# A change to a kernel

A Trainium2 kernel in raw Bass. Each change is traced through the code before it is run; then its result is given, and at the end why.

## The inputs

From the reference program:

~~~python
kernel_name = 'mk_prb_d4_jaxref_r8_b40d29'
~~~

The reference program's inputs, by name, type and shape:

~~~text
L0_attn_x: float32 [16, 256, 128]
L0_attn_Wq: float32 [128, 128]
L0_attn_bq: float32 [128]
L0_attn_Wk: float32 [128, 128]
L0_attn_bk: float32 [128]
L0_attn_Wv: float32 [128, 128]
L0_attn_bv: float32 [128]
L0_attn_Wo: float32 [128, 128]
L0_attn_bo: float32 [128]
L0_ffn_weight: float32 [128, 128]
L0_ffn_alpha: float32 [1]
L0_ffn_bias: float32 [128]
L1_attn_norm_scale: float32 [128]
L1_attn_wq: float32 [128, 16, 64]
L1_attn_wk: float32 [128, 16, 64]
L1_attn_wv: float32 [128, 16, 64]
L1_attn_w_out: float32 [16, 64, 128]
L1_attn_b_out: float32 [128]
L1_ffn_gate_w: float32 [128, 8]
L1_ffn_gate_b: float32 [8]
L1_ffn_w1: float32 [8, 128, 512]
L1_ffn_w3: float32 [8, 128, 512]
L1_ffn_w2: float32 [8, 512, 128]
L2_attn_w_qkv: float32 [384, 128]
L2_attn_w_out: float32 [128, 128]
L2_ffn_Wr: float32 [128, 8]
L2_ffn_br: float32 [8]
L2_ffn_ln_g: float32 [128]
L2_ffn_ln_b: float32 [128]
L2_ffn_W1: float32 [8, 128, 512]
L2_ffn_b1: float32 [8, 512]
L2_ffn_W2: float32 [8, 512, 128]
L2_ffn_b2: float32 [8, 128]
L3_attn_W_kv_down: float32 [128, 128]
L3_attn_W_k_up: float32 [128, 128]
L3_attn_W_v_up: float32 [128, 128]
L3_attn_W_q: float32 [128, 128]
L3_attn_W_q_rope: float32 [128, 32]
L3_attn_W_k_rope: float32 [128, 32]
L3_attn_W_o: float32 [128, 128]
L3_ffn_gate_w: float32 [128, 8]
L3_ffn_gate_b: float32 [8]
L3_ffn_w1: float32 [8, 128, 512]
L3_ffn_b1: float32 [8, 512]
L3_ffn_w2: float32 [8, 512, 128]
L3_ffn_b2: float32 [8, 128]
L3_ffn_ws1: float32 [128, 512]
L3_ffn_bs1: float32 [512]
L3_ffn_ws2: float32 [512, 128]
L3_ffn_bs2: float32 [128]
~~~

## The kernel

This version passes the check below. Parts that the changes do not touch are left out, as marked.

~~~python
from contextlib import ExitStack
import numpy as np
import concourse.bass as bass
from concourse import mybir
ALU = mybir.AluOpType
ACT = mybir.ActivationFunctionType
AX = mybir.AxisListType
F32 = mybir.dt.float32
BF16 = mybir.dt.bfloat16
HALF = mybir.dt.float16
I32 = mybir.dt.int32
P = 128
SEQ = 256
CHUNK = 512
TILES = CHUNK // P
TOKENS = 16 * SEQ
ALL = TOKENS // P
NCH = TOKENS // CHUNK
HEADS = 16
# ... lines 20 to 23 left out
HD1 = 64
ROPE = 32
STEPS = 16
VW = HD1 + 2
LINE = 384
# ... lines 29 to 33 left out
SCALE1 = HD1 ** -0.5
# ... lines 35 to 54 left out
        self.sem, self.per, self.base, total = sem, per, {}, 0
# ... lines 56 to 60 left out
    def wait(self, eng, stage, i, k=0):
# ... lines 62 to 92 left out
def build_program(nc, A, out):
    ctx = ExitStack()
    with ctx:
        def sb(name, shape, dt=F32):
            return ctx.enter_context(nc.sbuf_tensor(name, shape, dt))
        def bank(name):
            return ctx.enter_context(nc.psum_tensor(name, [P, CHUNK], F32))
# ... lines 100 to 108 left out
        head_rows = nc.dram_tensor("head_rows", [2, HEADS, 3, 8, CHUNK], HALF).ap()
# ... lines 110 to 112 left out
        ident = sb("ident", [P, P])
        ident16 = sb("ident16", [P, P], BF16)
        mask16 = sb("mask16", [P, P], BF16)
        before = sb("before", [P, P])
        head_pick = sb("head_pick", [P, 4])
        pick16 = sb("pick16", [E, E * P], HALF)
# ... lines 119 to 123 left out
        cos_t = sb("cos_t", [P, SEQ])
        sin_t = sb("sin_t", [P, SEQ])
# ... lines 126 to 134 left out
        b2 = sb("b2", [E, 2, 2, P], HALF)
        wm = sb("wm", [P, 2, 3, PIECES * P], HALF)
        wm2 = sb("wm2", [P, 2, 2, PIECES * P], HALF)
        experts = {1: wm, 2: wm2, 3: wm}
        region = sb("region", [P, 4096])
        w1 = wm2[:, :, 0, :]
        W1Q, W1K, W1V, W1O = 0, 1024, 2048, 3072
        w3d = region[:, 0:128]
        w3k = region[:, 128:256]
        w3v = region[:, 256:384]
        w3q = region[:, 384:512]
        w3o = region[:, 512:640]
        w3qr = region[:, 640:672]
        w3kr = region[:, 672:704]
        ws1 = region[:, 1024:1536]
        ws2 = region[:, 1536:2048].rearrange("p (n d) -> p n d", n=FB)
        bs2_row = region[0:1, 2560:2560 + P]
        rope_w = region[:, 2048:2560].rearrange("p (n r c) -> p n r c", n=4, r=4)
        stats8 = sb("stats8", [P, TILES, 8])
        stats, mv4 = stats8[:, :, 0:6], stats8[:, :, 6:8]
        mv = sb("mv", [P, ALL, 2])
        rstd = sb("rstd", [P, 4, ALL])
        sc = sb("sc", [P, 9, ALL])
        gate_w = sb("gate_w", [P, 2, ALL])
        slot_no = sb("slot_no", [P, 2, ALL], I32)
        cnt = sb("cnt", [P, 4, E])
        tile_e = sb("tile_e", [P, 2, MOST])
        tile_ei = sb("tile_ei", [1, MOST], I32)
        dest_no = sb("dest_no", [P, 4], I32)
        dest_f = sb("dest_f", [P, 4])
        xnT = sb("xnT", [P, CHUNK])
        v1 = sb("v1", [P, TILES, HEADS * HD1])
        qT = sb("qT", [P, 4, CHUNK])
        kT = sb("kT", [P, 2, CHUNK])
        tmp = sb("tmp", [P, 2, CHUNK])
        prob = sb("prob", [P, 3, CHUNK])
        probT = sb("probT", [P, 2, CHUNK])
        nmax = sb("nmax", [P, 4, 2])
        psum_row = sb("psum_row", [P, 4, 2])
        rrow = sb("rrow", [P, 4, 2])
        b1_row = sb("b1_row", [P, P])
# ... lines 176 to 181 stand in the diff
        xn = tmp[:, 0, :].rearrange("p (t d) -> p t d", t=TILES)
        w0 = qT[:, 2, :].rearrange("p (n d) -> p n d", n=4)
        w0f = kT[:, 1, 0:P]
        prob_flat = prob[:, :, :].rearrange("p a c -> p (a c)")
        tern = prob_flat[:, 0:3 * P].rearrange("p (n d) -> p n d", n=3)
        mask32 = prob_flat[:, 3 * P:4 * P]
        rows = v1[0:ROWS, 0, 0:P]
        head_sum = prob_flat[:, 4 * P:5 * P]
        blank = prob_flat[:, 5 * P:5 * P + 4 * ROW].rearrange("p (t c) -> p t c", t=4)
        pick32 = probT[0:E, :, :].rearrange("p a c -> p (a c)").rearrange("p (e d) -> p e d", e=E)
        b2_32 = oT[0:E, 1, 0:2 * P].rearrange("p (n d) -> p n d", n=2)
        w2raw = v1[:, 1, 0:4 * P].rearrange("p (n i) -> p n i", n=4)
        lg = qT[:, :, :].rearrange("p a (b t e) -> p (a b) t e", b=2, e=E)
        flat1 = v1[:, :, :].rearrange("p t c -> p (t c)")
        hids = [flat1[:, c * CHUNK:(c + 2) * CHUNK].rearrange("p (h c) -> p h c", h=2) for c in (0, 5)]
        hb = flat1[:, 2 * CHUNK:4 * CHUNK].bitcast(HALF).rearrange("p (h n c) -> p h n c", h=2, n=2)
        x32 = flat1[:, 4 * CHUNK:5 * CHUNK].rearrange("p (b c) -> p b c", b=2)
        xb = kT[:, 0, :].bitcast(HALF).rearrange("p (b n c) -> p b n c", b=2, n=2)
        xg = prob_flat[:, 0:4 * ROW].rearrange("p (b t c) -> p b t c", b=2, t=2)
        xg_b = [prob_flat[:, 2 * ROW * b:2 * ROW * (b + 1)]
                .rearrange("p (t c) -> p t c", t=2) for b in range(2)]
        y_sb = probT[:, 0, :].rearrange("p (b t d) -> p b t d", b=2, t=2)
        x16 = [a.bitcast(HALF).rearrange("p (n c) -> p n c", n=2) for a in (xnT[:, :], tmp[:, 1, :])]
        q16 = qT[:, 0:2, :].rearrange("p a c -> p (a c)").bitcast(HALF).rearrange("p (b n c) -> p b n c", b=2, n=2)
        k16 = kT[:, :, :].rearrange("p a c -> p (a c)").bitcast(HALF).rearrange("p (b n c) -> p b n c", b=2, n=2)
# ... lines 207 to 213 stand in the diff
        p16_2 = flat1[:, 4 * LINE:8 * LINE].bitcast(HALF).rearrange("p (b n c) -> p b n c", b=2, n=2)
        N_P16 = 4
        parts = flat1[:, 8 * LINE:8 * LINE + 2 * CHUNK].bitcast(HALF).rearrange("p (n c) -> p n c", n=4)
        rot = prob[:, 0:2, :]
        rotated = prob[:, 2, :]
        shared_h = flat1[:, 0:4 * CHUNK].rearrange("p (n c) -> p n c", n=4)
        cT3 = oT[:, 1, :]
        k_stack = kT[:, :, :].rearrange("p a c -> p (a c)").bitcast(HALF).rearrange("p (g c) -> p g c", g=4)
        nm_rows = xnT[0:4, 0:SEQ].bitcast(HALF).rearrange("p (b c) -> p b c", b=2)
        nm_own = nm16[:, :, :].rearrange("p b (q a h) -> p b a q h", a=2, h=2)
        o_tok, oT2 = tmp[:, 1, :], tmp[:, 0, :]
        kept = {}
        for layer, free in ((2, wm), (3, wm2)):
            far = free[:, 0, :, :].rearrange("p n c -> p (n c)")
            near = free[:, 1, :, :].rearrange("p n c -> p (n c)")
            n_v = TILES * 2 * HEADS * VW2
            kept[layer] = {
                "xT": far[:, 0:2 * ALL * P].bitcast(F32).rearrange("p (i c) -> p i c", i=NCH),
                "v": [near[:, b * n_v:(b + 1) * n_v].rearrange("p (t n h c) -> p t n h c", t=TILES, n=2, h=HEADS)
                      for b in range(2)],
                "q": [near[:, 2 * n_v + b * CHUNK:2 * n_v + (b + 1) * CHUNK] for b in range(2)],
                "k": [near[:, 2 * n_v + (2 + b) * CHUNK:2 * n_v + (3 + b) * CHUNK] for b in range(2)],
                "p": [p16_2[:, b, :, :] for b in range(2)]
                + [near[:, at:at + 4 * LINE].rearrange("p (n c) -> p n c", n=2)
                   for at in (2 * n_v + 4 * CHUNK, 2 * n_v + 4 * CHUNK + 4 * LINE)]}
        def stack4(a):
            return a.rearrange("p (j c) -> p j c", j=4)
        far_stacks = load2[:, :].bitcast(HALF)
        near_stacks = qT[:, :, :].rearrange("p a c -> p (a c)").bitcast(HALF)
        tail_stack = stack4(region[:, 3072:4096].bitcast(HALF))
        head_q = {2: [stack4(near_stacks[:, 0:2048]), stack4(near_stacks[:, 2048:4096]), tail_stack,
                      stack4(prob_flat[:, 0:1024].bitcast(HALF))],
                  3: [stack4(far_stacks[:, 0:2048]), stack4(far_stacks[:, 4096:6144]), stack4(near_stacks[:, 0:2048]),
                      stack4(kT[:, :, :].rearrange("p a c -> p (a c)").bitcast(HALF))]}
# ... lines 248 to 252 left out
        mo = [bank("mo0"), bank("mo1")]
        pt = bank("pt")
        ob = bank("ob")
        duo = ctx.enter_context(nc.psum_tensor("duo", [P, 2, CHUNK], F32))
        trio = [mo[0], mo[1], pt]
        sco = [duo[:, 0, :], duo[:, 1, :]]
        shared_up_bank = [mo[0], mo[1], ob, sco[0]]
# ... lines 260 to 305 left out
        k_made = event("k_made", A1=8)
# ... lines 307 to 309 left out
        v_ones = sem("v_ones")
        v_ones2 = sem("v_ones2")
        max_full = event("max_full", A=2 * STEPS)
        diag_made = event("diag_made", A1=STEPS)
# ... lines 314 to 407 left out
        CONSTS = [(ident[:, :], "ident"), (mask32, "causal"), (head_sum, "head_sum"),
# ... lines 409 to 415 left out
        def _(sp):
# ... lines 417 to 432 left out
            for n, name in enumerate(("L1_ffn_gate_b", "L2_ffn_br", "L3_ffn_gate_b")):
                load(rb[:, n, :], A[name].rearrange("(a p) -> a p", a=1).broadcast_to([P, E]), const_in)
# ... lines 435 to 439 left out
            load(alpha, A["L0_ffn_alpha"].rearrange("(a p) -> a p", a=1).broadcast_to([P, 1]), att_in[0])
# ... lines 441 to 450 left out
            load(region[:, W1Q:W1Q + 1024], A["L1_attn_wq"].rearrange("d h e -> d (h e)"), att_in[1])
            load(region[:, W1K:W1K + 1024], A["L1_attn_wk"].rearrange("d h e -> d (h e)"), att_in[1])
            load(region[:, W1V:W1V + 1024], A["L1_attn_wv"].rearrange("d h e -> d (h e)"), att_in[1])
            load(region[:, W1O:W1O + 1024].rearrange("p (j d) -> p j d", j=8), A["L1_attn_w_out"].rearrange("h e d -> (h e) d").rearrange("(j p) d -> p j d", p=P), att_in[1])
            load(b1_row[0:1, :], A["L1_attn_b_out"].rearrange("(a p) -> a p", a=1), att_in[1])
            sp.wait_ge(const_in, 16 * N_CONST)
            for l in TOP:
                dst = slot_rows[l].rearrange("(t p) c -> p t c", p=P)
                for t in range(4):
                    n = len(range(t, SLOT_TILES[l] * SLOTS // P, 4))
                    sp.dma_start(dst[:, t:SLOT_TILES[l] * SLOTS // P:4, :],
                                 blank[:, t:t + 1, :].broadcast_to([P, n, ROW])).then_inc(blank_sent, 16)
            def feed_attention(layer):
# ... lines 464 to 470 left out
                def put_rows(n, kind):
# ... lines 472 to 475 left out
                    for b, plane in enumerate(planes[kind]):
                        sp.dma_start(head_rows[kind][:, b, :, :], parts[:, plane, :]).then_inc(rows_put[kind], 16)
                def load_heads(n, g, kind):
                    if n:
                        s_full.wait(sp, stage, n - 1, 8 * g + 7)
                    if layer == 3:
                        proj_read_v.wait(sp, stage, n, rope_made[kind])
                        sp.dma_start((head_q[3], head_k3)[kind][g][0:HEAD0, :, :],
                                     rope[kind][0:HEAD0, :].rearrange("p (o c) -> p o c", o=1)
                                     .broadcast_to([HEAD0, 4, CHUNK])).then_inc(stack_in[g], 16)
                    sp.wait_ge(rows_put[kind], put_count(layer, n + 1))
                    own = head_rows[kind][4 * g:4 * g + 4]
                    if layer == 3:
                        sp.dma_start((head_q[3], head_k3)[kind][g][HEAD0:HEAD0 + OWN_ROWS, :, :],
                                     own.rearrange("j b e c -> (b e) j c")).then_inc(stack_in[g], 16)
                    elif kind:
                        sp.dma_start(k_stack[0:4 * OWN_ROWS, g, :], own.rearrange("j b e c -> (j b e) c"))\
                            .then_inc(stack_in[g], 16)
                    else:
                        for j in range(4):
                            sp.dma_start(head_q[2][g][OWN_ROWS * j:OWN_ROWS * (j + 1), j, :],
                                         own[j].rearrange("b e c -> (b e) c")).then_inc(stack_in[g], 16)
                def send_rows(i, e):
                    g, b = e // 2, e % 2
                    nm_turned.wait(sp, stage, i, e)
                    own = slice(SEQ * b, SEQ * (b + 1))
                    row = MAX_ROW[layer]
                    sp.dma_start(head_q[layer][g][row:row + 1, :, own], nm_rows[:, b, :]).then_inc(nm_in[b], 16)
# ... lines 504 to 532 left out
            def feed_experts(layer):
                sp.wait_ge(rows_sent[layer], 16 * ALL * TOP[layer])
                stage_closed(sp, f"A{layer}")
                def step(s, half, b, first):
# ... lines 537 to 542 left out
            def feed_combine(layer):
# ... lines 544 to 546 left out
                def step(c, half, b, first):
                    if not first:
                        x_made.wait(sp, f"C{layer}", c - 2)
                    for j in range(TOP[layer]):
                        sp.dma_start(qT[:, 2 * b + j, :].rearrange("p (t d) -> p t d", t=TILES),
                                     results[layer][bass.ds(c * CHUNK + TOKENS * j, CHUNK), :]
# ... lines 553 to 578 left out
        def _(pool):
            pool.memset(pow_half[:, :], -0.5).then_inc(setup_g, 1)
            pool.wait_ge(setup_g, 1)
            def norms(layer):
# ... lines 583 to 590 left out
                link(pool.tensor_scalar(rstd[:, 0, :], mv[:, :, 1], LN_EPS, None, ALU.add))
                last = pool.tensor_tensor(rstd[:, 1, :], rstd[:, 0, :], pow_half[:, :], ALU.pow)
                if layer in (1, 2):
                    link(last)
                    link(pool.tensor_tensor(rstd[:, 2, :], rstd[:, 1, :], rstd[:, 1, :], ALU.mult))
                    link(pool.tensor_tensor(rstd[:, 0, :], rstd[:, 2, :], mv[:, :, 1], ALU.mult))
                    link(pool.tensor_scalar(rstd[:, 2, :], rstd[:, 0, :], RMS_EPS if layer == 1 else LN_EPS,
                                            None, ALU.add))
                    link(pool.tensor_tensor(rstd[:, 0, :], rstd[:, 2, :], pow_half[:, :], ALU.pow))
                    last = pool.tensor_tensor(rstd[:, 3, :], rstd[:, 1, :], rstd[:, 0, :], ALU.mult)
# ... lines 601 to 606 left out
            def attention(layer):
# ... lines 608 to 621 left out
                for i in range(NCH):
                    for p in range(STEPS):
                        if layer == 1:
                            if p + 1 < STEPS or i < NCH - 1:
                                step1(diag_made, pool, i, p + 1)
# ... lines 627 to 635 left out
            def send_results(layer):
                def step(s, half, b, first):
# ... lines 638 to 666 left out
        def _(act):
# ... lines 668 to 676 left out
            copy(w2t[:, :, :], mo[0][:, :].rearrange("p (n i) -> p n i", n=4)).then_inc(setup_a, 1)
# ... lines 678 to 707 left out
            copy(w1[:, 0, :], region[:, :]).then_inc(w1_high, 1)
# ... lines 709 to 741 left out
            def experts_act(layer):
# ... lines 743 to 763 left out
                def step(s, half, b, first):
# ... lines 765 to 768 left out
                    for h in range(2):
# ... lines 770 to 784 left out
                        if h == 0:
                            if not (start or (isinstance(s, int) and s == 1)):
                                y_sent_before(act, b, half)
# ... lines 788 to 804 left out
                def y_sent_before(eng, b, half):
                    results_sent(eng, layer, b, half - 1)
# ... lines 807 to 815 left out
            def attention(layer):
# ... lines 817 to 848 left out
                def exps(i, p, h):
# ... lines 850 to 853 left out
                    own = slice(LINE * h, LINE * (h + 1))
                    act.activation(p32_2[:, p % 2, own], src, ACT.Exp)
                    act.activation(kept[layer]["p"][p % N_P16][:, 0, own], src, ACT.Exp).then_inc(p_high.sem, 1)
# ... lines 857 to 899 left out
            def v_evac(i, j):
                v_full.wait(act, "A1", i, j)
                copy(v16[:, j % 2, :, 0, :, 0:HD1], misc[:, :].rearrange("p (t h c) -> p t h c", t=TILES, h=2))\
                    .then_inc(v_high.sem, 1)
            def exps(i, p, h):
                s_full.wait(act, "A1", i, 2 * p + h)
                step1(p_low, act, i, 2 * (p - 1) + h)
                act.activation(p32[:, h, :], mo[h][:, :], ACT.Exp)
                act.activation(p16[:, p % 2, h, 0, :], mo[h][:, :], ACT.Exp).then_inc(p_high.sem, 1)
# ... lines 909 to 960 left out
        def _(pe):
            def mm(dst, lhsT, rhs, start, stop):
                return pe.matmul(dst, lhsT, rhs, start=start, stop=stop)
            def mm3(dst, left, right, start, stop):
                mm(dst, left(0), right(0), start, False)
                mm(dst, left(1), right(0), False, False)
                return mm(dst, left(0), right(1), False, stop)
            pe.wait_ge(const_in, 16 * N_CONST)
            pe.transpose(misc[:, 0:ROWS], rows[:, :], ident[0:ROWS, 0:ROWS]).then_inc(setup_pe, 1)
            pe.wait_ge(setup_a, 2)
            pe.wait_ge(setup_v, 1)
            mm(misc[:, 0:1], ones[:, :], tsum[:, 0:1], True, True).then_inc(setup_pe, 1)
            pe.wait_ge(att_in[0], 16 * N_ATT[0])
            for n in range(4):
                ins = pe.transpose(mo[0][:, n * P:(n + 1) * P], w2raw[:, n, :], ident[:, :])
            ins.then_inc(setup_pe, 1)
            pe.wait_ge(setup_v, 6)
            pe.transpose(misc[:, 0:P], tern[:, 2, :], ident[:, :]).then_inc(setup_pe, 1)
# ... lines 979 to 983 left out
            def turn_x(stage, i, dst=misc):
                xn_made.wait(pe, stage, i, 3)
                for t in range(TILES):
                    ins = pe.transpose(dst[:, t * P:(t + 1) * P], xn[:, t, :], ident[:, :])
                ins.then_inc(xn_turned.sem, 1)
            def finish(stage, i):
                yT_made.wait(pe, stage, i, 0)
                for t in range(TILES):
                    ins = pe.transpose(misc[:, t * P:(t + 1) * P], yT[:, t * P:(t + 1) * P], ident[:, :])
                ins.then_inc(y_turned.sem, 1)
            def shared_up(c, n):
                if c:
                    sh_act.wait(pe, "S3", c - 1, n)
                mm(shared_up_bank[n][:, :], ws1[:, n * P:(n + 1) * P], turned_rows_of(3, c), True, True)\
                    .then_inc(sh_up.sem, 1)
            def shared_down(c, n):
                dst = shared_out[c % 2]
                if n == 0:
                    if c >= 2:
                        sh_added.wait(pe, "S3", c - 2)
                    for t in range(TILES):
                        mm(dst[:, P * t:P * (t + 1)], ones[0:1, :], bs2_row, t == 0, False)
                sh_act.wait(pe, "S3", c, n)
                for t in range(TILES):
                    ins = mm(dst[:, P * t:P * (t + 1)], shared_h[:, n, P * t:P * (t + 1)], ws2[:, n, :], False,
                             n == FB - 1 and t == TILES - 1)
                ins.then_inc(sh_down.sem, 1)
            def router(layer):
# ... lines 1012 to 1021 left out
                def turn_chunk(i, first):
# ... lines 1023 to 1025 left out
                    for t in range(TILES):
                        ins = pe.transpose(pt[:, t * P:(t + 1) * P], xn[:, t, :], ident[:, :])
                    ins.then_inc(xn_turned.sem, 1)
                def logits(i):
                    xT_made.wait(pe, stage, i)
                    for t in range(TILES):
                        ins = mm(misc[:, bass.ds(i * (TILES * E) + t * E, E)], tile_of(layer, i, t),
# ... lines 1033 to 1048 left out
                mm(misc[:, 0:ALL * E], before[:, :], chosen, True, True)
                mm(misc[:, ALL * E:2 * ALL * E], ones[:, :], chosen, True, True).then_inc(ranks_full.sem, 1)
# ... lines 1051 to 1059 left out
            def experts_pe(layer):
# ... lines 1061 to 1066 left out
                def turn_rows(s, b, half, start):
                    pe.wait_ge(xg_in[b], half * 16 + 16 * (1 + parity_tiles(layer, b)))
                    if not start:
                        xl_made.wait(pe, stage, s - 2, xl_last)
                    for t in range(2):
                        ins = pe.transpose(pt[:, SLOTS * b + P * t:SLOTS * b + P * (t + 1)], xg_b[b][:, t, 0:P],
                                           ident[:, :])
                    ins.then_inc(xg_turned.sem, 1)
                def up(s, b, h, e, start):
                    if h == 0:
                        xl_made.wait(pe, stage, s, xl_last)
                    for n, bank_, full in ((0, sco[h], up_full), (1, mo[h], gate_full))[:2 if layer == 1 else 1]:
# ... lines 1079 to 1089 left out
                def down(s, b, h, e, start):
# ... lines 1091 to 1094 left out
                    for t in range(2):
                        y = dst[:, P * t:P * (t + 1)]
                        if h == 0 and layer > 1:
                            for hl in range(2):
                                mm(y, pick16[:, bass.ds(e * P, P)], b2[:, layer - 2, hl, :], t == 0 and hl == 0, False)
# ... lines 1100 to 1108 left out
                def step(s, half, b, e_before, e, load_next):
# ... lines 1110 to 1112 left out
                    for h in range(2):
# ... lines 1114 to 1118 left out
                        if h == 0 and not end:
                            turn_rows(s + 1, 1 - b, half + b, start)
                    return e_next
                def run(s, half, count):
                    e_before, e = None if isinstance(s, int) and s == 0 else expert(s - 1), expert(s)
                    for k in range(count):
                        e_before, e = e, step(s + k, half + k // 2, k % 2, e_before, e, k < count - 1)
# ... lines 1126 to 1134 left out
            def attention(layer):
# ... lines 1136 to 1141 left out
                def project(dst, w, src):
                    mm(dst[:, :], w, src, True, True).then_inc(proj_full.sem, 1)
                def rope(dst, n, src):
                    project(dst, rope_w[:, n, :, :].rearrange("p r c -> p (r c)"), src)
                def values(i, dst, w, src):
                    for t in range(TILES):
                        ins = mm(dst[:, t * P:(t + 1) * P], src(t), w, t == 0, t == TILES - 1)
# ... lines 1149 to 1187 left out
                def twice(a):
                    return a.rearrange("p (o c) -> p o c", o=1).broadcast_to([P, 2, P])
# ... lines 1190 to 1192 left out
                nm_bank = [misc[0:4, 0:P], misc[0:4, P:SEQ]] if layer == 2 else                     [duo[0:4, 0, LINE:CHUNK], duo[0:4, 1, LINE:CHUNK]]
                def turn_maxima(i, e):
# ... lines 1195 to 1197 left out
                    for qt in range(2):
                        ins = mm(nm_bank[qt], nm16[:, e % 2, 4 * qt:4 * qt + 4], ident_h[:, :], True, True)
                    ins.then_inc(nm_full.sem, 1)
                def maxima(i, p):
# ... lines 1202 to 1207 left out
                    q0, k0 = SEQ * b, SEQ * b
                    for qt in range(2):
                        for h in range(2):
                            q, k = rows_of(g, jj, h, MAX_ROW[layer])
                            mm(duo[:, h, P * qt:P + SEQ * qt], q[:, q0 + P * qt:q0 + P * qt + P], k[:, k0:k0 + P + P * qt],
                               qt == 0, False)
                    for h in range(2):
                        mm(own_tiles(duo[:, h, 0:LINE]), ident16[:, :], twice(mask16[:, :]), False, True)\
                            .then_inc(max_full.sem, 1)
                def scores(i, p):
# ... lines 1218 to 1220 left out
                    q0, k0 = SEQ * b, SEQ * b
                    for kt in range(2):
                        for h in range(2):
# ... lines 1224 to 1227 left out
                            mm(trio[u % 3][:, SEQ * kt:SEQ + P * kt], k[:, k0 + P * kt:k0 + P * kt + P],
                               q[:, q0 + P * kt:q0 + SEQ], kt == 0, False)
                    for h in range(2):
                        mm(own_tiles(trio[(2 * p + h) % 3][:, 0:LINE]), mask16[:, :], twice(ident16[:, :]), False, True)\
                            .then_inc(s_full.sem, 1)
                def average(i, parity, p):
# ... lines 1234 to 1237 left out
                    for h in range(2):
                        for qt in range(2):
                            at = SLOT * (8 * h + 4 * jj + 2 * b + qt)
                            for kt in range(qt + 1):
                                for pl, vl in ((0, 0), (1, 0), (0, 1)):
                                    c = LINE * h + P * (qt + kt)
                                    ins = mm(ob[:, at:at + SLOT], after["p"][p % N_P16][:, pl, c:c + P],
# ... lines 1245 to 1247 left out
                def turn_o(i):
# ... lines 1249 to 1253 left out
                    for t in range(TILES):
                        ins = pe.transpose(acc[:, t * P:(t + 1) * P], o_tok[:, t * P:(t + 1) * P], ident[:, :])
                    ins.then_inc(o_turned.sem, 1)
                def out_proj(i):
# ... lines 1258 to 1260 left out
                    for t in range(TILES):
                        ins = mm(acc[:, P * t:P * (t + 1)], oT2[:, P * t:P * (t + 1)], w2t[:, 3, :] if layer == 2 else w3o,
# ... lines 1263 to 1282 left out
                        if more:
                            prepare(i + 1, p)
                    if not more:
                        average(i, parity, STEPS - 2)
                        average(i, parity, STEPS - 1)
                        turn_o(i)
                        out_proj(i)
                for p in PREPARE:
                    prepare(0, p)
                for p in range(-LEAD[layer], 0):
                    at = rows_ahead(layer, p, True)
                    if at:
                        turn_maxima(*at)
                    maxima(*ahead(layer, p, True))
                for i in range(NCH):
                    chunk(i, i % 2, i < NCH - 1)
            with pe.Fori(0, NCH) as i:
                turn_x("L0", i)
                xT_made.wait(pe, "L0", i, 0)
                for n, dst in enumerate((sco[0], sco[1], pt)):
                    mm(dst[:, :], w0[:, n, :], xnT[:, :], True, True).then_inc(proj_full.sem, 1)
                mm(acc[:, :], w0f, xnT[:, :], True, False)
                proj_read_a.wait(pe, "L0", i, 3)
                mm(ob[:, :], head_sum, qT[:, 1, :], True, True).then_inc(proj_full.sem, 1)
                proj_read_v.wait(pe, "L0", i, 1)
                mm(acc[:, :], w0[:, 3, :], oT[:, 0, :], False, True).then_inc(acc_full.sem, 1)
                finish("L0", i)
            pe.sem_inc(done["pe"], 1)
            router(1)
# ... lines 1312 to 1318 stand in the diff
                    ins = pe.transpose(ob[:, t * P:(t + 1) * P], xn[:, t, :], ident[:, :])
                ins.then_inc(xn_turned.sem, 1)
            def q_proj(i, j, parity):
                if j == 0:
                    xT_low.wait(pe, "A1", i)
                step1(v_made, pe, i, j - 1)
                mm3(misc[:, :], w1_block(W1Q, j), lambda hl: x16[parity][:, hl, :], True, True).then_inc(q_full.sem, 1)
            def k_proj(i, j, parity):
                step1(oT_made, pe, i, j - 3)
                mm3(ob[:, :], w1_block(W1K, j), lambda hl: x16[parity][:, hl, :], True, True).then_inc(k_full.sem, 1)
            def v_proj(i, j, parity):
                q_made.wait(pe, "A1", i, j)
                for t in range(TILES):
                    ins = mm3(misc[:, t * P:(t + 1) * P], lambda hl: x16[parity][:, hl, t * P:(t + 1) * P],
                              w1_block(W1V, j), t == 0, t == TILES - 1)
                ins.then_inc(v_full.sem, 1)
            def head_rows(h):
                return slice(HD1 * h, HD1 * (h + 1))
            def maxima(i, p):
                j, b = p // 2, p % 2
                if b == 0:
                    q_high.wait(pe, "A1", i, j)
                    k_high.wait(pe, "A1", i, j)
                for qt in range(2):
                    for h in range(2):
                        step1(nmax_made, pe, i, 2 * (p - 1) + h)
                        r, q0 = head_rows(h), SEQ * b + P * qt
                        ins = mm(sco[h][:, SEQ * qt:SEQ * (qt + 1)], q16[r, j % 2, 0, q0:q0 + P],
                                 k16[r, j % 2, 0, SEQ * b:SEQ * (b + 1)], True, True)
                        if qt:
                            ins.then_inc(max_full.sem, 1)
            def scores(i, p):
                j, b = p // 2, p % 2
                diag_made.wait(pe, "A1", i, p)
                if b == 0:
                    q_made.wait(pe, "A1", i, j)
# ... lines 1355 to 1362 stand in the diff
                            r, k0 = head_rows(h), SEQ * b + P * kt
                            end = ql == 1 and kt == 1
                            ins = mm(mo[h][:, SEQ * kt:SEQ * (kt + 1)], k16[r, j % 2, kl, k0:k0 + P],
                                     q16[r, j % 2, ql, SEQ * b:SEQ * (b + 1)], False, end)
                            if end:
                                ins.then_inc(s_full.sem, 1)
            def average(i, p):
                j, b = p // 2, p % 2
                if b == 0:
                    v_made.wait(pe, "A1", i, j)
                step1(o_made, pe, i, p - 1)
                for h in range(2):
                    p_low.wait(pe, "A1", i, 2 * p + h)
                    for qt in range(2):
                        at = (2 * h + qt) * VW
                        for kt in range(2):
                            for pl, vl in ((0, 0), (1, 0), (0, 1)):
                                k0 = SEQ * kt + P * qt
                                ins = mm(pt[:, at:at + HD1 + 1], p16[:, p % 2, h, pl, k0:k0 + P],
                                         v16[:, j % 2, 2 * b + kt, vl, h, 0:HD1 + 1],
                                         (h, qt, kt, pl, vl) == (0, 0, 0, 0, 0), (h, qt, kt, vl) == (1, 1, 1, 1))
                ins.then_inc(av_full.sem, 1)
            def turn_o(i, j):
                o_made.wait(pe, "A1", i, 2 * j + 1)
                step1(k_made, pe, i, j + 2) if not (isinstance(i, int) and i == NCH - 1 and j + 2 >= 8) else None
                for t in range(TILES):
                    ins = pe.transpose(ob[:, t * P:(t + 1) * P], o_tok1[:, j % 2, t, :], ident[:, :])
                ins.then_inc(o_turned.sem, 1)
            def out_proj(i, j):
                oT_made.wait(pe, "A1", i, j)
                if j == 0:
                    step1(x_made, pe, i, -1)
                    for t in range(TILES):
                        mm(acc[:, P * t:P * (t + 1)], ones[0:1, :], b1_row[0:1, :], t == 0, False)
                for t in range(TILES):
                    ins = mm(acc[:, P * t:P * (t + 1)], oT[:, j % 2, P * t:P * (t + 1)],
                             region[:, W1O + P * j:W1O + P * (j + 1)], False, j == 7 and t == TILES - 1)
# ... lines 1400 to 1465 left out
        def _(dve):
# ... lines 1467 to 1469 left out
            dve.tensor_scalar(tsum[:, 2:3], tsum[:, 1:2], 0.7 / (P * P), None, ALU.mult).then_inc(setup_v, 1)
            dve.tensor_scalar(tsum[:, 3:4], tsum[:, 1:2], -0.7 / (P * P), None, ALU.mult).then_inc(setup_v, 1)
            dve.wait_ge(setup_v, 3)
            dve.tensor_scalar(tern[:, 1, :], tern[:, 0, :], tsum[:, 3:4], alpha, ALU.is_lt, ALU.mult)\
                .then_inc(setup_v, 1)
            dve.tensor_scalar(tern[:, 2, :], tern[:, 0, :], tsum[:, 2:3], alpha, ALU.is_gt, ALU.mult)\
# ... lines 1476 to 1478 left out
            dve.tensor_tensor(bias0[:, :], cols[:, COL["L0_attn_bo"]:COL["L0_attn_bo"] + 1],
                              cols[:, COL["L0_ffn_bias"]:COL["L0_ffn_bias"] + 1], ALU.add).then_inc(setup_v, 1)
            dve.tensor_copy(ident16[:, :], ident[:, :]).then_inc(setup_v, 1)
# ... lines 1482 to 1506 left out
            def normalise(stage, i, dst, slot, k):
                for t in range(TILES):
                    tile = i * TILES + t
                    dve.tensor_scalar(dst(tile, t), x[:, bass.ds(tile, 1), :].rearrange("p a d -> p (a d)"),
                                      mv[:, bass.ds(tile, 1), 0:1].rearrange("p a d -> p (a d)"),
                                      rstd[:, slot, bass.ds(tile, 1)],
                                      ALU.subtract, ALU.mult).then_inc(xn_made.sem, 1)
# ... lines 1514 to 1517 left out
            def finish(stage, i):
                y_turned.wait(dve, stage, i, 0)
                dst = x[:, bass.ds(i * TILES, TILES), :]
                dve.tensor_tensor(dst, dst, misc[:, :].rearrange("p (t d) -> p t d", t=TILES), ALU.add)\
                    .then_inc(x_made.sem, 1)
            def along(a, n=ALL, m=E):
                return a.rearrange("p (t o) -> p t o", o=1).broadcast_to([P, n, m])
            def across(a, n=ALL, m=E):
                return a.rearrange("p (o e) -> p o e", o=1).broadcast_to([P, n, m])
            def best(ch, src, onehot, top, first, rank):
                ch.link(dve.tensor_reduce(top, src, AX.X, ALU.max))
                ch.link(dve.tensor_tensor(first, src, along(top), ALU.is_equal))
                ch.link(dve.tensor_tensor(first, first, across(rank_w[:, :]), ALU.mult))
                ch.link(dve.tensor_reduce(rank, first, AX.X, ALU.max))
                ch.link(dve.tensor_tensor(onehot, first, along(rank), ALU.is_equal))
            def add_shared(c):
                sh_down.wait(dve, "S3", c, FB - 1)
                dst = x[:, TILES * c:TILES * (c + 1), :]
                dve.tensor_tensor(dst, dst, shared_out[c % 2][:, :].rearrange("p (t d) -> p t d", t=TILES), ALU.add)\
                    .then_inc(sh_added.sem, 1)
            def router(layer):
# ... lines 1539 to 1551 left out
                dve.tensor_tensor(lg[:, 0, :, :], misc[:, 0:ALL * E].rearrange("p (t e) -> p t e", t=ALL),
                                  across(rb[:, layer - 1, :]), ALU.add).then_inc(lg_made.sem, 1)
# ... lines 1554 to 1558 left out
                if layer == 2:
                    ch.last(dve.tensor_tensor(lg[:, 3, :, :], lg[:, 0, :, :], along(sc[:, 0, :]), ALU.subtract))
                    route_exp.wait(dve, "T2", 0)
                    ch.link(dve.tensor_reduce(sc[:, 1, :], lg[:, 4, :, :], AX.X, ALU.add))
                    ch.link(dve.reciprocal(gate_w[:, 0, :], sc[:, 1, :]))
                    chosen = lg[:, 1, :, :]
                else:
                    ch.link(dve.scalar_tensor_tensor(out=lg[:, 3, :, :], in0=lg[:, 1, :, :], scalar=-BIG,
                                                     in1=lg[:, 0, :, :], op0=ALU.mult, op1=ALU.add))
                    best(ch, lg[:, 3, :, :], lg[:, 4, :, :], sc[:, 1, :], lg[:, 2, :, :], sc[:, 8, :])
                    ch.last(dve.tensor_tensor(sc[:, 2, :], sc[:, 1, :], sc[:, 0, :], ALU.subtract))
                    ch.link(dve.tensor_tensor(lg[:, 5, :, :], lg[:, 1, :, :], lg[:, 4, :, :], ALU.add))
                    route_exp.wait(dve, f"T{layer}", 0)
                    ch.link(dve.tensor_scalar(sc[:, 4, :], sc[:, 3, :], 1.0, 2.0 if layer == 1 else 1.0,
                                              ALU.add, ALU.mult))
                    ch.link(dve.reciprocal(gate_w[:, 0, :], sc[:, 4, :]))
                    ch.link(dve.tensor_tensor(gate_w[:, 1, :], gate_w[:, 0, :], sc[:, 3, :], ALU.mult))
# ... lines 1576 to 1583 left out
                while reach < ALL:
                    ch.last(dve.tensor_copy(b[:, 0:reach, :], a[:, 0:reach, :]))
                    ch.link(dve.tensor_tensor(b[:, reach:ALL, :], a[:, reach:ALL, :], a[:, 0:ALL - reach, :], ALU.add))
# ... lines 1587 to 1594 left out
                ch.link(dve.tensor_reduce(cnt[:, 1, :], cmp, AX.X, ALU.add))
                pair = small[:, 0:E * E].rearrange("p (e f) -> p e f", e=E)
                ch.link(dve.tensor_tensor(pair, across(cnt[:, 1, :], E), before_e[:, :, :], ALU.mult))
                ch.link(dve.tensor_reduce(cnt[:, 2, :], pair, AX.X, ALU.add))
                ch.link(dve.tensor_tensor(cnt[:, 3, :], cnt[:, 2, :], cnt[:, 1, :], ALU.add))
                at = lg[:, 7, :, :]
                ch.link(dve.tensor_tensor(at, a, tile_sum, ALU.subtract))
                ch.link(dve.tensor_tensor(at, at, in_tile, ALU.add))
                ch.link(dve.scalar_tensor_tensor(out=at, in0=across(cnt[:, 2, :]), scalar=float(SLOTS), in1=at,
                                                 op0=ALU.mult, op1=ALU.add))
                for j in range(TOP[layer]):
                    ch.link(dve.tensor_tensor(lg[:, 0, :, :], lg[:, (1, 4)[j], :, :], at, ALU.mult))
                    ch.link(dve.tensor_reduce(sc[:, 2, :], lg[:, 0, :, :], AX.X, ALU.add))
# ... lines 1608 to 1613 left out
                ch.link(dve.tensor_reduce(tile_e[:, 0, 0:n_tiles], big, AX.X, ALU.add))
                ch.link(dve.tensor_scalar(tile_e[:, 0, 0:n_tiles], tile_e[:, 0, 0:n_tiles], float(E - 1), None, ALU.min))
                ch.last(dve.tensor_scalar(tile_e[:, 1, 0:n_tiles], tile_e[:, 0, 0:n_tiles], -1.0, float(E),
                                          ALU.mult, ALU.add))
# ... lines 1618 to 1623 left out
            def experts_dve(layer):
# ... lines 1625 to 1640 left out
                def gate(s, h, hid=hids[0]):
# ... lines 1642 to 1644 left out
                    dve.scalar_tensor_tensor(out=hid[:, h, :], in0=hids[1][:, h, :], scalar=1.0, in1=sco[h][:, :],
                                             op0=ALU.add, op1=ALU.mult).then_inc(gated.sem, 1)
                    gated.wait(dve, stage, s, 2 * h)
                    gate_full.wait(dve, stage, s, h)
                    dve.tensor_tensor(hid[:, h, :], hid[:, h, :], mo[h][:, :], ALU.mult).then_inc(gated.sem, 1)
                def place(s, b):
                    f = dest_f[:, 2 * b:2 * b + 2]
                    dve.tensor_scalar(f, xg_b[b][:, :, FIRST_COL], tile_e[:, 1, bass.ds(s, 1)], float(TOKENS),
                                      ALU.not_equal, ALU.mult).then_inc(dest_f_made.sem, 1)
                    dest_f_made.wait(dve, stage, s, 0)
                    dve.tensor_tensor(f, f, xg_b[b][:, :, ID_COL], ALU.add).then_inc(dest_f_made.sem, 1)
# ... lines 1656 to 1662 left out
                place(0, 0)
                def step(s, half, b, first):
                    end = isinstance(s, int) and s == last
                    start = isinstance(s, int) and s == 0
                    for h in range(2):
# ... lines 1668 to 1679 left out
                        if h == 0:
                            if not end:
                                rows_low(s + 1, 1 - b, start)
                            if not start:
                                place_int(s - 1, 1 - b, half - 1 + b)
                                dest_made.wait(dve, stage, s - 1)
                            if not end:
                                place(s + 1, 1 - b)
# ... lines 1688 to 1693 left out
            def combine(layer):
# ... lines 1695 to 1697 left out
                def step(c, half, b, first):
                    dve.wait_ge(yc_in[b], half * (16 * TOP[layer]) + (16 * TOP[layer] + before_layer))
                    for j in range(TOP[layer]):
                        for t in range(TILES):
                            tile = c * TILES + t
                            xt = x[:, bass.ds(tile, 1), :].rearrange("p a d -> p (a d)")
                            last = dve.scalar_tensor_tensor(out=xt, in0=qT[:, 2 * b + j, t * P:(t + 1) * P],
                                                            scalar=gate_w[:, j, bass.ds(tile, 1)], in1=xt,
                                                            op0=ALU.mult, op1=ALU.add)
# ... lines 1707 to 1726 left out
            def attention(layer):
# ... lines 1728 to 1754 left out
                def low(i, n, src, by):
                    proj_read_a.wait(dve, stage, i, proj_read_a.per[stage] - 2 + n // 2)
                    take(dve.scalar_tensor_tensor(out=parts[:, n + 1, :], in0=src[:, :], scalar=by,
                                                  in1=parts[:, n, :], op0=ALU.mult, op1=ALU.subtract))
                def both(a):
                    return a.rearrange("p (b c) -> p b c", b=2)
                def times(i, n, src, full, by):
                    proj_full.wait(dve, stage, i, full)
                    table = (cos_t, sin_t)[n]
                    take(dve.scalar_tensor_tensor(
                        out=both(rot[:, n, :]), in0=both(src[:, :]), scalar=by,
                        in1=table[:, :].rearrange("p (b c) -> p b c", b=1).broadcast_to([P, 2, SEQ]),
                        op0=ALU.mult, op1=ALU.mult))
                def rotated_parts(i, first, dst, low_rows):
                    proj_read_v.wait(dve, stage, i, first - 1)
                    take(dve.tensor_tensor(rotated, rot[:, 0, :], rot[:, 1, :], ALU.add))
# ... lines 1771 to 1809 left out
                def turn_rows(i, e):
# ... lines 1811 to 1814 left out
                    src = misc[0:4, 0:SEQ].rearrange("p (q c) -> p q c", q=2) if layer == 2 else duo[0:4, :, LINE:CHUNK]
# ... lines 1816 to 1822 left out
                def scale_o(i, g):
# ... lines 1824 to 1827 left out
                    place = o_tok.rearrange("p (t g j h d) -> p t g j h d", t=TILES, g=4, j=2, h=2)
                    for h in range(2):
                        ins = dve.tensor_tensor(
                            place[:, :, g, :, h, :], got[:, h, :, 0:8].rearrange("p (j t) d -> p t j d", j=2),
                            r16[:, h, :].rearrange("p (j t o) -> p t j o", j=2, o=1).broadcast_to([P, TILES, 2, 8]),
                            ALU.mult)
                    ins.then_inc(o_made.sem, 1)
                def add(event, made, i, k):
                    event.wait(dve, stage, i, k)
                    dst = x[:, bass.ds(i * TILES, TILES), :]
                    dve.tensor_tensor(dst, dst, acc[:, :].rearrange("p (t d) -> p t d", t=TILES), ALU.add)\
                        .then_inc(made.sem, 1)
                def chunk(i, parity, more):
                    begun = not (isinstance(i, int) and i == 0)
                    for p in range(STEPS):
# ... lines 1843 to 1852 left out
                        if p == (9 if layer == 2 else 3) and begun:
                            add(acc_full, x_made, i - 1, 0)
                        if more:
                            prepare(i + 1, 1 - parity, p)
                    if not more:
                        scale_o(i, 3)
                        add(acc_full, x_made, i, 0)
                for p in PREPARE:
                    prepare(0, 0, p)
                for p in range(-LEAD[layer], 0):
                    at = rows_ahead(layer, p, True)
                    if at:
                        turn_rows(*at)
                    maxima(*ahead(layer, p, True))
                chunks1(dve, chunk)
            dve.wait_ge(x_in, 16 * NCH)
            with dve.Fori(0, NCH) as i:
                measure("N0", i)
            dve.wait_ge(rstd_made, 1)
            with dve.Fori(0, NCH) as i:
                normalise("L0", i, to_xn, 1, 0)
                proj_read_a.wait(dve, "L0", i, 1)
                dve.tensor_tensor(qT[:, 0, :], oT[:, 0, :], yT, ALU.add).then_inc(proj_read_v.sem, 1)
                proj_full.wait(dve, "L0", i, 3)
                dve.tensor_tensor(oT[:, 0, :], kT[:, 0, :], ob[:, :], ALU.mult).then_inc(proj_read_v.sem, 1)
                finish("L0", i)
                x_made.wait(dve, "L0", i)
                measure("L0", i)
            dve.sem_inc(done["dve"], 1)
            split(1)
            dve.wait_ge(w1_high, 1)
            dve.tensor_tensor(w1[:, 1, :], region[:, :], w1[:, 0, :], ALU.subtract).then_inc(w1_low, 1)
            dve.wait_ge(w1_low, 1)
            dve.memset(v16[:, :, :, 0, :, HD1:HD1 + 1], 1.0).then_inc(v_ones, 1)
# ... lines 1887 to 1892 stand in the diff
                col = COL["L1_attn_norm_scale"]
                dve.scalar_tensor_tensor(out=x16[parity][:, 1, :], in0=ob[:, :], scalar=cols[:, col:col + 1],
                                         in1=x16[parity][:, 0, :], op0=ALU.mult, op1=ALU.subtract)\
                    .then_inc(xT_low.sem, 1)
            def q_low(i, j):
                q_high.wait(dve, "A1", i, j)
                dve.scalar_tensor_tensor(out=q16[:, j % 2, 1, :], in0=misc[:, :], scalar=SCALE1,
                                         in1=q16[:, j % 2, 0, :], op0=ALU.mult, op1=ALU.subtract)\
                    .then_inc(q_made.sem, 1)
            def k_low(i, j):
                k_high.wait(dve, "A1", i, j)
                dve.tensor_tensor(k16[:, j % 2, 1, :], ob[:, :], k16[:, j % 2, 0, :], ALU.subtract)\
                    .then_inc(k_made.sem, 1)
            def v_low(i, j):
                v_high.wait(dve, "A1", i, j)
                dve.tensor_tensor(v16[:, j % 2, :, 1, :, 0:HD1], misc[:, :].rearrange("p (t h c) -> p t h c", t=TILES, h=2),
                                  v16[:, j % 2, :, 0, :, 0:HD1], ALU.subtract).then_inc(v_made.sem, 1)
            def maxima(i, p):
                for h in range(2):
                    max_full.wait(dve, "A1", i, 2 * p + h)
# ... lines 1913 to 1923 stand in the diff
                got = pt[:, 0:4 * VW].rearrange("p (g c) -> p g c", g=4)
                rr = rrow[:, :, :].rearrange("p a c -> p (a c)")[:, 4 * b:4 * b + 4]
                dve.reciprocal(rr, got[:, :, HD1]).then_inc(rrow_made.sem, 1)
                rrow_made.wait(dve, "A1", i, p)
                dve.tensor_tensor(o_tok1[:, j % 2, 2 * b:2 * b + 2, :].rearrange("p q (h c) -> p h q c", h=2),
                                  got[:, :, 0:HD1].rearrange("p (h q) c -> p h q c", h=2),
                                  rr.rearrange("p (h q o) -> p h q o", h=2, o=1).broadcast_to([P, 2, 2, HD1]), ALU.mult)\
                    .then_inc(o_made.sem, 1)
            def add_out(i):
                acc_full.wait(dve, "A1", i)
                dst = x[:, bass.ds(i * TILES, TILES), :]
                dve.tensor_tensor(dst, dst, acc[:, :].rearrange("p (t d) -> p t d", t=TILES), ALU.add)\
                    .then_inc(x_made.sem, 1)
            def chunk(i, parity, more):
                begun = not (isinstance(i, int) and i == 0)
                for p in range(STEPS if more else STEPS + 1):
                    if p < STEPS:
                        if p + 1 < STEPS:
                            maxima(i, p + 1)
                        elif more:
                            maxima(i + 1, 0)
                    if p >= 1:
                        scale_o(i, p - 1)
                    elif begun:
                        scale_o(i - 1, STEPS - 1)
                    j = p // 2 + 1
                    if p < STEPS and (j < 8 or more):
                        if p % 2 == 0:
                            q_low(i + j // 8, j % 8)
# ... lines 1953 to 1995 left out
def constants():
# ... lines 1997 to 2000 left out
    freqs = np.outer(inv_freq, np.arange(SEQ, dtype=f32)).astype(f32)
    sign = np.where(p % ROPE < ROPE // 2, -1.0, 1.0).astype(f32)
    own = (head[:, None] == np.arange(4)[None, :]).astype(f32)
    return {
        "ident": np.eye(P, dtype=f32),
        "causal": np.where(p[None, :] <= p[:, None], 0.0, -1e30).astype(f32),
        "head_sum": (p[:, None] // 8 == p[None, :] // 8).astype(f32),
        "head_pick": own,
        "expert_pick": np.repeat(np.eye(E, dtype=f32)[:, :, None], P, axis=2),
        "rank_w": np.broadcast_to(np.arange(E, 0, -1, dtype=f32), (P, E)).copy(),
        "before": np.triu(np.ones((P, P), f32), 1),
        "before_e": np.broadcast_to(np.tril(np.ones((E, E), f32), -1), (P, E, E)).copy(),
        "multiples": np.broadcast_to(np.arange(0, TOKENS, SLOTS, dtype=f32), (P, TOKENS // SLOTS)).copy(),
        "tile_no": np.broadcast_to(np.arange(MOST, dtype=f32), (P, MOST)).copy(),
# ... lines 2015 to 2036 left out
~~~

## The check

Each version is built for the chip and then run in the instruction-level simulator with its race detector on. The run must end, and the outputs must be finite and agree with the reference within bounds. A version can fail by a data race, a semaphore race, a deadlock, NaN or inf, wrong values, a read of memory that it has not written, or a refusal by the build. The simulator fills memory that was never written with NaN and refuses most reads of bytes that still belong to an earlier tile.

## Change 1, to the kernel above

~~~diff
--- before.py
+++ after.py
@@ -176,6 +176,7 @@
         sixteen16 = sb("sixteen16", [P, P], HALF)
         r16 = sb("r16", [P, 2, 8])
         ident_h = sb("ident_h", [P, P], HALF)
+        ident_64 = sb("ident_64", [P, HD1])
         nm16 = sb("nm16", [P, 2, 8], HALF)
         oT = sb("oT", [P, 2, CHUNK])
         yT = tmp[:, 1, :]
@@ -207,7 +208,7 @@
         p32 = flat1[:, 0:2 * CHUNK].rearrange("p (h c) -> p h c", h=2)
         p16 = flat1[:, 2 * CHUNK:6 * CHUNK].bitcast(HALF).rearrange("p (b h n c) -> p b h n c", b=2, h=2, n=2)
         o_tok1 = flat1[:, 6 * CHUNK:8 * CHUNK].rearrange("p (b t c) -> p b t c", b=2, t=TILES)
-        diag16 = region[:, 0:CHUNK].bitcast(HALF).rearrange("p (b h c) -> p b h c", b=2, h=2)
+        diag16 = region[:, 0:SEQ].bitcast(HALF).rearrange("p (b q s c) -> p b q s c", b=2, q=2, s=2)
         v16 = region[:, CHUNK:CHUNK + 16 * VW].bitcast(HALF)\
             .rearrange("p (b t n h c) -> p b t n h c", b=2, t=TILES, n=2, h=2)
         p32_2 = flat1[:, 0:4 * LINE].rearrange("p (b c) -> p b c", b=2)
@@ -1312,7 +1313,7 @@
             pe.wait_ge(w1_low, 1)
             def w1_block(offset, j):
                 return lambda hl: w1[:, hl, offset + j * P:offset + (j + 1) * P]
-            pe.wait_ge(v_ones, 4)
+            pe.wait_ge(v_ones, 5)
             def turn_x1(i):
                 xn_made.wait(pe, "A1", i, 3)
                 for t in range(TILES):
@@ -1355,8 +1356,10 @@
                     k_made.wait(pe, "A1", i, j)
                 for h in range(2):
                     step1(p_high, pe, i, 2 * (p - 1) + h)
-                    mm(mo[h][:, :].rearrange("p (a c) -> p a c", a=2), sixteen16[:, :],
-                       diag16[:, p % 2, h, :].rearrange("p (a c) -> p a c", a=1).broadcast_to([P, 2, SEQ]), True, False)
+                    r = head_rows(h)
+                    mm(mo[h][:, :].rearrange("p (a c) -> p a c", a=2), sixteen16[r, :],
+                       diag16[r, p % 2, :, :, :].rearrange("p (a q) s c -> p a (q s c)", a=1)
+                       .broadcast_to([HD1, 2, SEQ]), True, False)
                 for kl, ql in ((0, 0), (1, 0), (0, 1)):
                     for kt in range(2):
                         for h in range(2):
@@ -1887,6 +1890,8 @@
             dve.memset(v16[:, :, :, 1, :, HD1:HD1 + 1], 0.0).then_inc(v_ones, 1)
             dve.memset(sixteen16[:, :], 16.0).then_inc(v_ones, 1)
             dve.tensor_copy(ident_h[:, :], ident[:, :]).then_inc(v_ones, 1)
+            dve.tensor_tensor(ident_64[:, :], ident[:, 0:HD1], ident[:, HD1:P], ALU.add).then_inc(v_ones, 1)
+            dve.wait_ge(v_ones, 5)
             router(1)
             def x_low(i, parity):
                 xT_made.wait(dve, "A1", i)
@@ -1913,11 +1918,16 @@
                     dve.tensor_reduce(nmax[:, 2 * (p % 2) + h, :], sco[h][:, :].rearrange("p (q k) -> p q k", q=2),
                                       AX.X, ALU.max, negate=True).then_inc(nmax_made.sem, 1)
                 nmax_made.wait(dve, "A1", i, 2 * p + 1)
-                dve.scalar_tensor_tensor(
-                    out=diag16[:, p % 2, :, :].rearrange("p h (q c) -> p (h q) c", q=2),
-                    in0=ident[:, :].rearrange("p (o c) -> p o c", o=1).broadcast_to([P, 4, P]), scalar=1.0 / 16,
-                    in1=nmax[:, 2 * (p % 2):2 * (p % 2) + 2, :].rearrange("p h (q o) -> p (h q) o", o=1)
-                    .broadcast_to([P, 4, P]), op0=ALU.mult, op1=ALU.mult).then_inc(diag_made.sem, 1)
+                for h in range(2):
+                    for half in range(2):
+                        own = slice(HD1 * half, HD1 * (half + 1))
+                        ins = dve.scalar_tensor_tensor(
+                            out=diag16[HD1 * h:HD1 * (h + 1), p % 2, :, half, :],
+                            in0=ident_64[own, :].rearrange("p (o c) -> p o c", o=1).broadcast_to([HD1, 2, HD1]),
+                            scalar=1.0 / 16,
+                            in1=nmax[own, 2 * (p % 2) + h, :].rearrange("p (q o) -> p q o", o=1)
+                            .broadcast_to([HD1, 2, HD1]), op0=ALU.mult, op1=ALU.mult)
+                ins.then_inc(diag_made.sem, 1)
             def scale_o(i, p):
                 j, b = p // 2, p % 2
                 av_full.wait(dve, "A1", i, p)
~~~

### Trace

1. The hunks in order.
- Hunk 1 adds the SBUF tensor `ident_64`, [128, 64] fp32.
- Hunk 2 shrinks `diag16` from `region[:, 0:512]` to `region[:, 0:256]`, with layout (b, q, s, c) in place of (b, h, c).
- Hunk 3 raises the PE wait on `v_ones` from 4 to 5.
- Hunk 4 makes the opening matmul of `scores` contract over 64 partitions `r = head_rows(h)` of `sixteen16` and `diag16`, into banks `mo[0]`, `mo[1]`.
- Hunk 5 adds a DVE add that writes `ident_64`, a fifth increment of `v_ones`, and a DVE wait for 5.
- Hunk 6 replaces one `scalar_tensor_tensor` on 128 partitions with four on 64 partitions; only the last increments `diag_made`.

2. Space and shape. `ident_64` costs 256 bytes per partition; the total cannot be formed, as several allocations are left out. `region[:, 0:SEQ]` is 256 fp32, so 512 halves, and c = 512 / 8 = 64. One b slot is 256 halves: b = 0 takes bytes 0 to 511, b = 1 bytes 512 to 1023. `v16` starts at fp32 column 512, byte 2048, beyond both.

3. `v_ones`. The DVE increments: memset of 1.0, memset of 0.0, memset of `sixteen16`, copy to `ident_h`, and now the add. That makes 5, matching `pe.wait_ge(v_ones, 5)` and `dve.wait_ge(v_ones, 5)`. Both waits ask for the full count, so no subset of increments meets them. Other waits on `v_ones` may stand in lines left out. The DVE wait puts the write of `ident_64` before its first read in `maxima`. `ident` arrives under `const_in` and the DVE already copied from it to `ident16` earlier in its stream.

4. Value of `ident_64`. Row p is `ident[p, 0:64] + ident[p, 64:128]`, so element (p, c) is 1 where c = p mod 64. Both inputs start at partition 0 and all 128 rows are written.

5. The four writes for p = 0 (b = 0, `nmax` slots 0 and 1):
- h 0, half 0: out partitions 0 to 63, s = 0; inputs 0 to 63, slot 0.
- h 0, half 1: out 0 to 63, s = 1; inputs 64 to 127, slot 0.
- h 1, half 0: out 64 to 127, s = 0; inputs 0 to 63, slot 1.
- h 1, half 1: out 64 to 127, s = 1; inputs 64 to 127, slot 1.
For p = 7 and p = 15, b = 1 and the slots are 2 and 3. Each out is [64, 2, 64], as are both broadcast inputs. Together the four cover every partition, q and s of the slot, with disjoint bytes.

6. Legality of those operands. The Trainium skill, "VectorE: DVE Perf Modes", states that the back end refuses a `scalar_tensor_tensor` whose SBUF inputs start on different partitions, and that such a pair in different quadrants is what exposes the hang. Here `in0=ident_64[own, :]` and `in1=nmax[own, ...]` share `own`, and the scalar is an immediate. The output starts in another quadrant on two of the four; the same page's model of held instructions takes the output's start quadrant apart from the inputs', so this shift is a form the engine has. The starts are 0 and 64 and each range is a whole half.

7. Does the bias land on the right column? `diag16[64h + r, b, q, s, c]` = (r == c) / 16 × `nmax[64s + r, 2b + h, q]`. The matmul sums 16 × that over r, giving at column 128q + 64s + c the value `nmax[64s + c, 2b + h, q]`. `nmax` partition n, index q, is the negated maximum of query 128q + n, from `sco[h][:, SEQ*qt:...]`. So column 128q + n gets its own query's value, as the score matmul's rhs `q16[r, ..., SEQ*b:SEQ*(b+1)]` needs. The half rounding of nmax / 16 is that of the old line. `"p (a q) s c -> p a (q s c)"` merges contiguous strides 128, 64, 1 into 256, and the broadcast to [64, 2, 256] gives 512 columns, one bank.

8. Matmul operands and banks. `sixteen16[r, :]` is [64, 128], and lhsT and rhs both start at 64h; out is 128 partitions. Do two row tiles meet in one bank? The Trainium skill, "PSUM — Partial Sum Buffer", warns that TensorE writes from different row tiles into one bank collide. Bank `mo[0]` now receives the opening matmul on rows 0 to 63 and the score matmuls with `r = head_rows(0)`; `mo[1]` receives only rows 64 to 127. Each bank has one row tile within `scores`. `start=True` clears the bank's bits, the matmul writes all 512 columns on four quadrants, and the six following matmuls per bank add onto set bits.

9. Reuse of `mo[h]` across trips. `step1(p_high, pe, i, 2*(p-1)+h)` still precedes the opening matmul; `p_high` is raised by the second Exp that reads `mo[h]`. For p = 1, h = 1 it waits on index 1. The body of `step1` is left out.

10. Read of `diag16` after write. `diag_made.wait(pe, "A1", i, p)` is met by the fourth write only. The PSUM page cited in step 8 gives the VectorE queue as strict FIFO, and the increment is attached to the last engine instruction, behind the three earlier ones. The count stays one per p, matching `A1=STEPS`, so the GpSimd wait `step1(diag_made, pool, i, p + 1)` keeps its numbers.

11. Overwrite of slot b at p + 2. All four writes stand after `nmax_made.wait(dve, "A1", i, 2*p+1)`, which follows `max_full.wait`. The DVE writes for p + 2 thus follow PE `maxima(p + 2)`. That PE `scores(p)` is issued before it depends on the PE loop in lines 1400 to 1465, left out. In the DVE loop, `maxima(i, p + 2)` runs on trip p + 1, before `scale_o(i, p)`, so the guard is the PE order, and the diff moves neither side.

12. Reuse of `nmax`. The reduce for p + 2 overwrites slots the four instructions of p read. Between them lie the reduces of p + 1 and the wait on `nmax_made` index 2(p + 1) + 1, raised by later DVE instructions, which closes it. No wait was removed with the old block.

13. Weighing. No printed line shows a fault. The riskiest new access is the partition-shifted write, inputs at 64 to out at 0 and the reverse, with its read by the 64-row matmul; the shared `own` slice keeps the inputs legal and `diag_made.wait(pe, "A1", i, p)` orders the read. The remaining risk is a build refusal of the shift or a race report on the three writes without their own increment. The forecast is a pass.

Verdict before the run: it passes the check (chance of passing: 85 in 100).

### Result

The version passed the check. It also gave the right result on a Trainium2 chip.

## Why change 1 passed

A near version failed with a data race:

~~~text
PsumBankConflict: PSUM bank conflict (core 0): PE WRITE(mo0) and the earlier PE WRITE(mo0) both use PSUM bank 2, partitions 0-31, and nothing orders them: the earlier instruction is PE instruction #212 and engine PE is only synchronized with PE instructions through #211. PSUM collision: two Tensor Engine matmuls from different row tiles (stationary operands at SBUF partitions 0 and 64, tiling mode 64x128) write the same PSUM bank quadrant (partitions 0-127 and 0-127) without ordering. The PE array runs different row tiles of one tiling mode concurrently; on trn2 this is NRT error 1004 (PSUM_COLLISION) at 4 or more fp32 columns per matmul and silently wrong sums at 1-2 columns.
[cut]
~~~

From that version to this one:

~~~diff
--- before.py
+++ after.py
@@ -209,5 +209,5 @@
         p16 = flat1[:, 2 * CHUNK:6 * CHUNK].bitcast(HALF).rearrange("p (b h n c) -> p b h n c", b=2, h=2, n=2)
         o_tok1 = flat1[:, 6 * CHUNK:8 * CHUNK].rearrange("p (b t c) -> p b t c", b=2, t=TILES)
-        diag16 = region[:, 0:SEQ].bitcast(HALF).rearrange("p (b h q c) -> p b h q c", b=2, h=2, q=2)
+        diag16 = region[:, 0:SEQ].bitcast(HALF).rearrange("p (b q s c) -> p b q s c", b=2, q=2, s=2)
         v16 = region[:, CHUNK:CHUNK + 16 * VW].bitcast(HALF)\
             .rearrange("p (b t n h c) -> p b t n h c", b=2, t=TILES, n=2, h=2)
@@ -1357,11 +1357,8 @@
                 for h in range(2):
                     step1(p_high, pe, i, 2 * (p - 1) + h)
-                for turn in range(2):
-                    for h in range(2):
-                        r = head_rows((h + turn) % 2)
-                        place = mo[h][:, :].rearrange("p (a q c) -> p a q c", a=2, q=2)
-                        mm(place[:, :, :, r], sixteen16[r, :],
-                           diag16[r, p % 2, h, :, :].rearrange("p (a q) c -> p a q c", a=1)
-                           .broadcast_to([HD1, 2, 2, HD1]), turn == 0, False)
+                    r = head_rows(h)
+                    mm(mo[h][:, :].rearrange("p (a c) -> p a c", a=2), sixteen16[r, :],
+                       diag16[r, p % 2, :, :, :].rearrange("p (a q) s c -> p a (q s c)", a=1)
+                       .broadcast_to([HD1, 2, SEQ]), True, False)
                 for kl, ql in ((0, 0), (1, 0), (0, 1)):
                     for kt in range(2):
@@ -1922,9 +1919,14 @@
                                       AX.X, ALU.max, negate=True).then_inc(nmax_made.sem, 1)
                 nmax_made.wait(dve, "A1", i, 2 * p + 1)
-                dve.scalar_tensor_tensor(
-                    out=diag16[:, p % 2, :, :, :].rearrange("p h q c -> p (h q) c"),
-                    in0=ident_64[:, :].rearrange("p (o c) -> p o c", o=1).broadcast_to([P, 4, HD1]), scalar=1.0 / 16,
-                    in1=nmax[:, 2 * (p % 2):2 * (p % 2) + 2, :].rearrange("p h (q o) -> p (h q) o", o=1)
-                    .broadcast_to([P, 4, HD1]), op0=ALU.mult, op1=ALU.mult).then_inc(diag_made.sem, 1)
+                for h in range(2):
+                    for half in range(2):
+                        own = slice(HD1 * half, HD1 * (half + 1))
+                        ins = dve.scalar_tensor_tensor(
+                            out=diag16[HD1 * h:HD1 * (h + 1), p % 2, :, half, :],
+                            in0=ident_64[own, :].rearrange("p (o c) -> p o c", o=1).broadcast_to([HD1, 2, HD1]),
+                            scalar=1.0 / 16,
+                            in1=nmax[own, 2 * (p % 2) + h, :].rearrange("p (q o) -> p q o", o=1)
+                            .broadcast_to([HD1, 2, HD1]), op0=ALU.mult, op1=ALU.mult)
+                ins.then_inc(diag_made.sem, 1)
             def scale_o(i, p):
                 j, b = p // 2, p % 2
~~~

The place most likely to break is the opening matmul of `scores`, which drops from 128 to 64 contracted partitions and so becomes a row-tile matmul. The deciding rule is in the Trainium skill, "PSUM — Partial Sum Buffer": TensorE writes from different row tiles may not use one bank at the same time, and software must order them. The message agrees with it.

The near version broke that rule. With `r = head_rows((h + turn) % 2)`, `mo[0]` was written from rows 0 to 63 on turn 0 and rows 64 to 127 on turn 1, and the score matmuls then returned to rows 0 to 63, with no wait between. That fits "PE WRITE(mo0) and the earlier PE WRITE(mo0)" with stationary operands at "partitions 0 and 64". The message does not name the source lines, so #212 is likely one of these opening matmuls.

Here `r = head_rows(h)` gives `mo[h]` the same row tile as its score matmuls. The four DVE writes make this possible: `out=diag16[HD1 * h:HD1 * (h + 1), p % 2, :, half, :]` gathers all 256 values of head h on that head's 64 partitions. The original kernel passed, likely because `sixteen16[:, :]` spanned all 128 rows; the message's rule concerns row tiles of one tiling mode.

The trace in hindsight. Step 8 decided it: each bank `mo[h]` receives one row tile within `scores`, the condition the near version broke. No step holds a falsehood. Step 2 left the space total unformed, step 3 allowed for unseen waits on `v_ones`, step 9 rested on the body of `step1`, and step 11 on the PE loop, all left out. Step 6 inferred the legality of the partition shift from the model of held instructions. The result settles both doubts of step 13: the build accepted the shift, no race was reported on the three writes without their own increment, and the chip run gave the right result.

To carry over. To carry over, when a change narrows a matmul to a 64-partition slice of its operands, list for each PSUM bank the start partition of every stationary operand that writes it, and check that matmuls of one tiling mode into one bank quadrant share a row tile or have a wait or an explicit drain between them.
